# A change to a kernel

A Trainium2 kernel in raw Bass. Each change is traced through the code before it is run; then its result is given, and at the end why.

## The inputs

From the reference program:

~~~python
kernel_name = 'mk_vit_tower_cls_d2_tok_img1024_r4_761f64'
~~~

The reference program's inputs, by name, type and shape:

~~~text
x: float32 [16, 3, 96, 96]
cls_tok: float32 [1, 1, 256]
L0_tok_Wp: float32 [768, 256]
L0_tok_bp: float32 [256]
L0_tok_ln1_g: float32 [768]
L0_tok_ln1_b: float32 [768]
L0_tok_ln2_g: float32 [256]
L0_tok_ln2_b: float32 [256]
L0_attn_Wq: float32 [256, 256]
L0_attn_bq: float32 [256]
L0_attn_Wk: float32 [256, 256]
L0_attn_bk: float32 [256]
L0_attn_Wv: float32 [256, 256]
L0_attn_bv: float32 [256]
L0_attn_Wo: float32 [256, 256]
L0_attn_bo: float32 [256]
L0_ffn_centroids: float32 [8, 256]
L0_ffn_ln_g: float32 [8, 256]
L0_ffn_ln_b: float32 [8, 256]
L0_ffn_w1: float32 [8, 1024, 256]
L0_ffn_b1: float32 [8, 1024]
L0_ffn_w2: float32 [8, 256, 1024]
L0_ffn_b2: float32 [8, 256]
L1_attn_w_q: float32 [256, 256]
L1_attn_w_k: float32 [256, 256]
L1_attn_w_v: float32 [256, 256]
L1_attn_w_o: float32 [256, 256]
L1_ffn_router_w: float32 [256, 8]
L1_ffn_router_b: float32 [8]
L1_ffn_w1: float32 [8, 256, 2048]
L1_ffn_w2: float32 [8, 1024, 256]
~~~

## The kernel

This version passes the check below. Parts that the changes do not touch are left out, as marked.

~~~python
from contextlib import ExitStack
import numpy as np
import concourse.bass as bass
from concourse import mybir
P = 128
IMAGES, CHANNELS, SIDE, PATCH = 16, 3, 96, 16
GRID = SIDE // PATCH
SEQ = GRID * GRID + 1
TOKENS = IMAGES * SEQ
TILES = -(-TOKENS // P)
ROWS = TILES * P
D = 256
DC = D // P
PD = PATCH * PATCH * CHANNELS
PC = PD // P
HEADS, HD = 16, 16
PAIRS = IMAGES // 2
PW = 2 * SEQ
HALF = TOKENS // 2
QPAD = 64
EXPERTS, FF = 8, 1024
FC = FF // P
WIN = P
WINDOWS = (TOKENS - EXPERTS) // WIN + EXPERTS
MIN_WINDOWS = -(-TOKENS // WIN)
DUMP = WINDOWS * WIN
SLOTS = DUMP + P
EPS = 1e-5
SCALE = HD ** -0.5
NEG = -1e30
WARM_MATMULS = 16
HALF_EVEN = 12582912.0
# ... lines 33 to 35 left out
ALU = mybir.AluOpType
ACT = mybir.ActivationFunctionType
AX = mybir.AxisListType
def constant_columns():
    p = np.arange(P)[:, None]
    token = np.arange(ROWS).reshape(TILES, P).T
    inv_freq = 1.0 / 10000.0 ** (np.arange(0, HD, 2, dtype=np.float32) / HD)
    angle = np.outer(np.arange(SEQ, dtype=np.float32), inv_freq.astype(np.float32))
    freq = (np.arange(P) % HD) // 2
    sign = np.where(np.arange(P) % 2 == 0, -1.0, 1.0)[:, None]
    q = np.arange(P) % QPAD
# ... lines 47 to 51 left out
    tables = {
# ... lines 53 to 56 left out
        "causal": np.tile(causal, (1, 8)),
        "head4": ((p // HD) % 4 == np.arange(4)[None, :]),
        "head2": ((p // SEQ) == (np.arange(D)[None, :] // HD) % 2),
        "of_image": (image[:, :, None] == np.arange(IMAGES)).reshape(P, -1),
        "is_patch": is_patch,
# ... lines 62 to 76 left out
    where, at = {}, 0
    for name, table in tables.items():
        where[name] = (at, at + table.shape[1])
        at += table.shape[1]
    join = lambda ts: np.concatenate([np.asarray(t, np.float32) for t in ts.values()], 1)
    return join(tables), join(row_tables), where
CONST, CONST_ROWS, CONST_AT = constant_columns()
CONST_FIRST = P + TILES
def vit_tower(nc, xp, cls_ln2b, Wp, ln1, bp, ln2_g, const, const_rows, wa0, ba0, wo0, bo0, cent, w1_0, w2_0, par_0, b2_0,
              wa1, router, router_b, w1_1, w2_1, out):
    with ExitStack() as ctx:
        def sb(name, shape, dt=F32):
            return ctx.enter_context(nc.sbuf_tensor(name, shape, dt))
        def sem(name):
            return ctx.enter_context(nc.semaphore(name))
        slots_in = nc.dram_tensor("slots_in", [SLOTS, D], F32)
        slots_out = nc.dram_tensor("slots_out", [SLOTS, D], F32)
        cst = sb("cst", [P, CONST.shape[1]])
        def table(name, rows=P):
            a, b = CONST_AT[name]
            return cst[0:rows, a:b]
        cst_rows = sb("cst_rows", CONST_ROWS.shape)
        image_of, patch_row = cst_rows[:, 0:ROWS], cst_rows[0:2, ROWS:2 * ROWS]
        ident = table("ident")
        identb = sb("identb", [P, P], BF16)
        causal_b = sb("causal_b", [P, 8 * SEQ], BF16)
        patches = sb("patches", [P, TILES, PD])
        wide = sb("wide", [P, IMAGES * D])
        patchT = wide[:, 0:PC * ROWS].rearrange("p (c n) -> p c n", n=ROWS)
        vD = wide[0:PW].rearrange("p (i d) -> p i d", d=D)
        wp_s = sb("wp_s", [P, PC, D])
        ln1_s = sb("ln1_s", [P, 2, PC])
# ... lines 109 to 156 left out
        kM = sb("kM", [P, 2, DC, 2, 4, SEQ])
        vM = sb("vM", [PW, 2, 2, D])
        sc = sb("sc", [P, 2, 2, 8 * SEQ])
        prob = sb("prob", [P, 2, HEADS, SEQ])
        smax = sb("smax", [P, 2, 2, 8])
        srec = sb("srec", [P, DC * PW])
        pT = sb("pT", [PW, 2, 8, P])
        lg = sb("lg", [P, TILES, EXPERTS])
        lmax = sb("lmax", [P, TILES])
# ... lines 166 to 193 left out
        psum = ctx.enter_context(nc.psum_tensor("psum", [P, 8, 512], F32))
        block = None
        S = {}
        def s(name):
            if name not in S:
                S[name] = sem(name)
            return S[name]
        class Chain:
            def __init__(self, eng, name):
                self.eng, self.sem, self.n, self.base = eng, s(name), 0, 0
            def __call__(self, ins):
                ins.then_inc(self.sem, 1)
                self.n += 1
                self.eng.wait_ge(self.sem, self.base + self.n)
            def post(self, ins):
                ins.then_inc(self.sem, 1)
                self.n += 1
                return self.n
            def until(self, ticket):
                self.eng.wait_ge(self.sem, ticket)
            def loop(self, index, per):
                self.start, self.per = self.n, per
                self.base = index * per
            def again(self, offset):
                self.n = self.start + offset
            def end(self, count):
                self.base, self.n = 0, self.start + count
        for name in ("dve_own", "act_own", "pool_own"):
            s(name)
        def loads(sp):
# ... lines 224 to 230 left out
            for dst, src in ((bp_s, bp), (ln2g_s, ln2_g)):
                sp.dma_start(dst[:], src.rearrange("(a d) -> a d", a=1).to_broadcast([P, D])).then_inc(s("in_rows"), 16)
            sp.dma_start(cls_s[:], cls_ln2b[:]).then_inc(s("in_rows"), 16)
            sp.dma_start(cst[:, CONST_FIRST:], const[:, CONST_FIRST:]).then_inc(s("in_const"), 16)
# ... lines 235 to 237 left out
            sp.dma_start(wo0_s[:], wo0[:]).then_inc(s("in_attn0"), 16)
            sp.dma_start(bo0_s[:], bo0.rearrange("(a d) -> a d", a=1).to_broadcast([P, D])).then_inc(s("in_attn0"), 16)
            sp.dma_start(cent_s[:], cent[:]).then_inc(s("in_moe0"), 16)
            sp.dma_start(wa1_s[:], wa1[:]).then_inc(s("in_attn1"), 16)
            sp.dma_start(router_s[:], router[:]).then_inc(s("in_moe1"), 16)
            sp.dma_start(routerb_s[:], router_b.rearrange("(a d) -> a d", a=1).to_broadcast([P, EXPERTS])).then_inc(s("in_moe1"), 16)
            sp.wait_ge(s("zeros"), 1)
            for slots in (slots_in, slots_out):
                sp.dma_start(slots[:, :].rearrange("(w p) d -> p w d", p=P),
                             zero[:].rearrange("p (o d) -> p o d", o=1).to_broadcast([P, SLOTS // P, D])).then_inc(s("slots_zeroed"), 16)
        ZEROED = 32
        def norm_vector(dve, do, src, dst, eps_done, prepare=None):
# ... lines 250 to 266 left out
        EMBED_STAGES = ([("patch", 0), ("patch", 1), ("patch_norm", 0), ("patch", 2), ("patch_norm", 1), ("patch", 3),
# ... lines 268 to 270 left out
        POWERS_OF = {"patch": 0, "y": 1, "h": 2}
        NORMS = 3 * TILES
        EMBED_POWERS = [stage for stage in EMBED_STAGES if stage[0] in POWERS_OF]
        def embed_vector(dve, do):
# ... lines 275 to 278 left out
            def mean_of(kind, i):
                return mv3[:, POWERS_OF[kind], i, 0:1]
            def rstd_of(kind, i):
                return rstd3[:, POWERS_OF[kind], i:i + 1]
            def statistics(kind, i, src, groups=1):
                width = src.shape[-1] // groups
                for g in range(groups):
                    counted = do.post(nc.vector.bn_stats(stats[:, i, g, :], src[:, g * width:(g + 1) * width]))
                do.until(counted)
                do(nc.vector.bn_aggr(mv3[:, POWERS_OF[kind], i, :], stats[:, i, 0:groups, :]))
                nc.vector.tensor_scalar(veps3[:, POWERS_OF[kind], i:i + 1], mv3[:, POWERS_OF[kind], i, 1:2], EPS, None,
                                        ALU.add).then_inc(s("veps_ready"), 1)
            def power_done(kind, i):
                dve.wait_ge(s("rstd_ready"), EMBED_POWERS.index((kind, i)) + 1)
            for stage, i in EMBED_STAGES:
# ... lines 294 to 310 left out
                elif stage == "h":
                    if i == 0:
                        dve.wait_ge(s("in_const"), 32)
                    power_done("y", i)
                    do(nc.vector.tensor_tensor(rstd_of("y", i), rstd_of("y", i), table("is_patch")[:, i:i + 1], ALU.mult))
                    do(nc.vector.scalar_tensor_tensor(out=xd[:, i, :], in0=x[:, i, :], scalar=mean_of("y", i), in1=ln2g_s[:],
                                                      op0=ALU.subtract, op1=ALU.mult))
# ... lines 318 to 331 left out
        def embed_gpsimd(pool):
            pool.wait_ge(s("in_first"), 16)
            for n, (kind, i) in enumerate(EMBED_POWERS):
                k = POWERS_OF[kind]
                pool.wait_ge(s("veps_ready"), n + 1)
                nc.gpsimd.tensor_tensor(rstd3[:, k, i:i + 1], veps3[:, k, i:i + 1], table("minus_half")[:, 0:1],
                                        ALU.pow).then_inc(s("rstd_ready"), 1)
        def two_banks(c):
            b = 2 * (c % 2)
            return psum[:, b:b + 2, :].rearrange("p b n -> p (b n)")[:, 0:ROWS]
        def patch_banks(i):
            b = 2 * (i % 2)
            return psum[:, b:b + 2, :].rearrange("p b n -> p (b n)")[:, 0:PD]
        def tile_bank(i):
            return psum[:, i, 0:D]
        def embed_scalar(act, do):
            act.wait_ge(s("in_embed"), 32)
            for c in range(PC):
                nc.scalar.activation(wpg_s[:, c, :], wp_s[:, c, :], ACT.Copy, scale=ln1_s[:, 0, c:c + 1]).then_inc(s("wpg_ready"), 1)
            act.wait_ge(s("in_first"), 16)
            nc.scalar.activation(identb[:], ident, ACT.Copy)
            for i in range(TILES):
                if i == 1:
                    for c in range(PC):
                        nc.scalar.activation(ln1b_s[:, c, :], ident, ACT.Identity, scale=0.0,
                                             bias=ln1_s[:, 1, c:c + 1]).then_inc(s("ln1b_ready"), 1)
                act.wait_ge(s("patchT_ps"), i + 1)
                nc.scalar.activation(patchT[:, :, i * P:(i + 1) * P], patch_banks(i).rearrange("p (c n) -> p c n", n=P),
                                     ACT.Copy).then_inc(s("patchT"), 1)
            act.wait_ge(s("in_const"), 32)
            nc.scalar.activation(causal_b[:], table("causal"), ACT.Copy).then_inc(s("identb_ready"), 1)
        def embed_tensor(pe):
            def turn(i):
                pe.wait_ge(s("patch_normed"), i + 1)
                if i >= 2:
                    pe.wait_ge(s("patchT"), i - 1)
                for c in range(PC):
                    last = nc.tensor.transpose(patch_banks(i)[:, c * P:(c + 1) * P], patches[:, i, c * P:(c + 1) * P], ident)
                last.then_inc(s("patchT_ps"), 1)
            def embed(i):
                pe.wait_ge(s("patchT"), i + 1)
                if i == 0:
                    pe.wait_ge(s("wpg_ready"), PC)
                if i >= 2:
                    pe.wait_ge(s("y_read"), i - 1)
                for c in range(PC):
                    last = nc.tensor.matmul(psum[:, 4 + i % 2, 0:D], patchT[:, c, i * P:(i + 1) * P], wpg_s[:, c, :],
                                            start=(c == 0), stop=(c == PC - 1))
                last.then_inc(s("y_ps"), 1)
            def row_constants(i):
                if i >= 2:
                    pe.wait_ge(s("h_made"), i - 1)
                nc.tensor.matmul(psum[:, 6 + i % 2, 0:D], patch_row[:, i * P:(i + 1) * P], cls_s[:],
                                 start=True, stop=True).then_inc(s("cls_ps"), 1)
# ... lines 386 to 410 left out
        def turn_tensor(pe, src, normed, turned):
            for i in range(TILES):
                pe.wait_ge(s("x_normed"), normed * TILES + i + 1)
                for c in range(DC):
                    last = nc.tensor.transpose(psum[:, i, c * P:(c + 1) * P], src[:, i, c * P:(c + 1) * P], ident)
                last.then_inc(s("turned_ps"), 1)
        def turn_scalar(act, dst, turned):
            for i in range(TILES):
                act.wait_ge(s("turned_ps"), turned * TILES + i + 1)
                nc.scalar.activation(dst[:, :, i * P:(i + 1) * P], psum[:, i, 0:DC * P].rearrange("p (c n) -> p c n", n=P),
                                     ACT.Copy).then_inc(s("turned"), 1)
        def bank(b, parts=P):
            return psum[0:parts, b, :]
        def reused(engine, semaphore, count):
            if not (isinstance(count, int) and count <= 0):
                engine.wait_ge(semaphore, count)
        def keep_warm(pe, b, count):
            for _ in range(count):
                nc.tensor.matmul(bank(b)[:, 0:8 * SEQ], identb[:], causal_b[:], start=True, stop=True)
        def attention(layer):
            done = layer * PAIRS
            read = layer * (PAIRS + 2) + 2
            L = f"_a{layer}"
            src = xT if layer == 0 else xTb
            weights = wa0_s if layer == 0 else wq1_s
            Q, K, V = (0, 1, 4) if layer == 0 else (0, 1, 2)
            halves = range(2)
            values = [("v", V, c, half) for half in halves for c in range(DC)]
            def queries_keys(half):
                groups = (Q, Q + 2, K, K + 2) if layer == 0 else (Q, K)
                return [("qk", g, c, half) for c in range(DC) for g in groups]
            by_key = [("t", p) for p in range(PAIRS)]
            units = values + queries_keys(0) + by_key + queries_keys(1)
            def read_count(upto, kind):
                return sum(unit[0] == kind for unit in units[:upto + 1])
            def unit_psum(n, parts=P):
                return psum[0:parts, n % 8, :]
            def project_tensor(pe):
                for n, unit in enumerate(units):
# ... lines 450 to 452 left out
                    if unit[0] == "t":
                        p = unit[1]
                        pe.wait_ge(s("v_read" + L), DC * (p // (PAIRS // 2) + 1))
                        for j in range(2):
                            for c in range(DC):
                                last = nc.tensor.transpose(
                                    unit_psum(n, PW)[:, j * D + c * P:j * D + (c + 1) * P],
                                    vT[:, c, 2 * p + j, :, :].rearrange("p o k -> p (o k)"), ident)
                    else:
# ... lines 462 to 466 left out
            def values_twice(c, half):
                return vT[:, c, half * IMAGES // 2:(half + 1) * IMAGES // 2, :, :]
            def twice(tokens):
                return tokens.rearrange("p (i o k) -> p i o k", o=1, k=SEQ).to_broadcast([P, IMAGES // 2, 2, SEQ])
            def project_vector(dve):
                count = 0
                for n, unit in enumerate(units):
# ... lines 474 to 482 left out
                    if layer == 0:
                        turn, part = count // 2, count % 2
                        reused(dve, s("rotated"), turn - 1)
                        images = lambda a: a.rearrange("p (i k) -> p i k", k=SEQ)
                        nc.vector.scalar_tensor_tensor(
                            out=images(sc[:, turn % 2, part, :]), in0=images(unit_psum(n)[:, 0:HALF]), scalar=ba0_s[:, g, c:c + 1],
                            in1=table("sin" if part else "cos").rearrange("p (o k) -> p o k", o=1).to_broadcast([P, IMAGES // 2, SEQ]),
                            op0=ALU.add, op1=ALU.mult).then_inc(s("qk_read" + L), 1)
                    else:
# ... lines 492 to 495 left out
            def project_gpsimd(pool):
                if layer == 0:
                    turn = 0
                    for unit in units:
                        if unit[0] == "qk" and unit[1] in (Q, K):
                            _, g, c, half = unit
                            dst = qr if g == Q else kr
                            pool.wait_ge(s("qk_read" + L), 2 * turn + 2)
                            nc.gpsimd.tensor_tensor(dst[:, c, half * HALF:(half + 1) * HALF], sc[:, turn % 2, 0, :],
                                                    sc[:, turn % 2, 1, :], ALU.add).then_inc(s("rotated"), 1)
                            turn += 1
                            if turn == 2 * DC:
                                first_spreads(pool)
            def first_spreads(pool):
                pool.wait_ge(s("rotated") if layer == 0 else s("qk_read" + L), 2 * DC)
                spread_gpsimd(pool, 0, 0)
                spread_gpsimd(pool, 1, 1)
            def project_scalar(act):
                for n, unit in enumerate(units):
                    if unit[0] == "v" and layer == 0:
                        _, g, c, half = unit
                        act.wait_ge(s("unit" + L), n + 1)
                        nc.scalar.activation(values_twice(c, half), twice(unit_psum(n)[:, 0:HALF]), ACT.Identity,
                                             bias=ba0_s[:, 4, c:c + 1]).then_inc(s("v_read" + L), 1)
                    if unit[0] == "t":
                        p = unit[1]
                        act.wait_ge(s("unit" + L), n + 1)
                        nc.scalar.activation(vD[:, 2 * p:2 * p + 2, :], unit_psum(n, PW).rearrange("p (j d) -> p j d", d=D),
                                             ACT.Copy).then_inc(s("t_read" + L), 1)
            def scores_psum(buf):
                return psum[:, 2 * buf:2 * buf + 2, 0:8 * SEQ]
            def scores_tensor(pe, p, buf):
                pe.wait_ge(s("kM_ready"), done + p + 1)
                if not early(p):
                    pe.wait_ge(s("sc_read"), done + p - 1)
                if layer == 1:
                    keep_warm(pe, 2 * buf, 4)
                for c in range(DC):
                    columns = slice(c * 4 * SEQ, (c + 1) * 4 * SEQ)
                    for j in range(2):
                        rows = slice(64 * j, 64 * j + QPAD)
                        for r in range(2):
                            if layer == 0:
                                nc.tensor.matmul(bank(2 * buf + r)[rows, columns], identb[:, rows], causal_b[:, columns],
                                                 start=True, stop=False)
                            last = nc.tensor.matmul(bank(2 * buf + r)[rows, columns], qW[64 * r:64 * r + 64, buf, c, j, :],
                                                    kM[64 * r:64 * r + 64, buf, c, j, :, :].rearrange("p a k -> p (a k)"),
                                                    start=(layer == 1), stop=True)
                last.then_inc(s("sc_ps"), 1)
            def early(p):
                return isinstance(p, int) and p < 2
            def turn_probs_tensor(pe, p, buf):
                pe.wait_ge(s("exp"), done + p + 1)
                if not (isinstance(p, int) and p == 0):
                    pe.wait_ge(s("pT_ready"), done + p)
                for g in range(8):
                    last = nc.tensor.transpose(bank(4 + g // 4, PW)[:, (g % 4) * P:(g % 4 + 1) * P],
                                               prob[:, buf, 2 * g:2 * g + 2, :].rearrange("p a k -> p (a k)"), ident)
                last.then_inc(s("pT_ps"), 1)
            def output_tensor(pe, p, buf):
                pe.wait_ge(s("pT_ready"), done + p + 1)
                pe.wait_ge(s("vM_ready"), done + p + 1)
                dst = bank(6 + buf)
                for g in range(8):
                    r, c, hp = g // 4, (g // 2) % 2, g % 2
                    row = 64 * r + 32 * hp
                    for j in range(2):
                        nc.tensor.matmul(dst[row:row + 32, c * PW + j * SEQ:c * PW + (j + 1) * SEQ],
                                         vM[:, buf, j, c * P + row:c * P + row + 32],
                                         pT[:, buf, g, 64 * j:64 * j + SEQ], start=True, stop=True, tile_position=(0, row))
                    last = nc.tensor.matmul(dst[row:row + 32, (DC + c) * PW:(DC + c + 1) * PW], table("head2", PW)[:, 0:2 * HD],
                                            pT[:, buf, g, :].rearrange("p (j q) -> p j q", j=2)[:, :, 0:SEQ],
                                            start=True, stop=True, tile_position=(0, row))
                last.then_inc(s("o_ps"), 1)
            def tensor(pe):
                pe.wait_ge(s("identb_ready"), 1)
                project_tensor(pe)
                for kind in ("qk", "t", "v"):
                    pe.wait_ge(s(f"{kind}_read" + L), read_count(len(units), kind))
                if layer == 1:
                    keep_warm(pe, 6, 8)
                scores_tensor(pe, 0, 0)
                scores_tensor(pe, 1, 1)
                if layer == 1:
                    keep_warm(pe, 6, 10)
                turn_probs_tensor(pe, 0, 0)
                with pe.Fori(1, PAIRS // 2) as u:
                    for b in range(2):
                        p = u * 2 + b
                        scores_tensor(pe, p, b)
                        turn_probs_tensor(pe, p - 1, 1 - b)
                        output_tensor(pe, p - 2, b)
                def finish(i):
                    pe.wait_ge(s("o_read"), read + min(PAIRS, -(-(i + 1) * P // PW)))
                    if i == TILES - 1:
                        pe.wait_ge(s("pT_ready"), done + PAIRS)
                    for c in range(DC):
                        if layer == 0:
                            last = nc.tensor.matmul(tile_bank(i), oT[:, c, i * P:(i + 1) * P], wo0_s[:, c, :], start=(c == 0), stop=(c == DC - 1))
                        else:
                            last = nc.tensor.transpose(tile_bank(i)[:, c * P:(c + 1) * P], oT[:, c, i * P:(i + 1) * P], ident)
                    last.then_inc(s("finished" + L), 1)
                pe.wait_ge(s("sc_read"), done + PAIRS - 1)
                finish(0)
                finish(1)
                turn_probs_tensor(pe, PAIRS - 1, 1)
                keep_warm(pe, 3, 6)
                output_tensor(pe, PAIRS - 2, 0)
                finish(2)
                keep_warm(pe, 3, 6)
                output_tensor(pe, PAIRS - 1, 1)
                finish(3)
                finish(4)
            def softmax_vector(dve, p, buf):
                heads = lambda a: a.rearrange("p r (n k) -> p r n k", k=SEQ)
                dve.wait_ge(s("sc_ps"), done + p + 1)
                nc.vector.reduce_max(smax[:, buf], heads(scores_psum(buf)), AX.X).then_inc(s("smax"), 1)
                dve.wait_ge(s("smax"), done + p + 1)
                if not early(p):
                    dve.wait_ge(s("exp"), done + p - 1)
                nc.vector.tensor_tensor(heads(sc[:, buf]), heads(scores_psum(buf)),
                                        smax[:, buf].rearrange("p r (n o) -> p r n o", o=1).to_broadcast([P, 2, 8, SEQ]),
                                        ALU.subtract).then_inc(s("sc_read"), 1)
            def output_vector(dve, p, buf):
                dve.wait_ge(s("o_ps"), done + p + 1)
                nc.vector.reciprocal(srec[:], bank(6 + buf)[:, DC * PW:2 * DC * PW]).then_inc(s("srec"), 1)
                dve.wait_ge(s("srec"), done + p + 1)
                dst = oT[:, :, bass.ds(p * PW, PW)]
                raw = bank(6 + buf)[:, 0:DC * PW].rearrange("p (c n) -> p c n", n=PW)
                rec = srec[:].rearrange("p (c n) -> p c n", n=PW)
                if layer == 0:
                    nc.vector.tensor_tensor(dst, raw, rec, ALU.mult).then_inc(s("o_read"), 1)
                else:
                    nc.vector.scalar_tensor_tensor(out=dst, in0=raw, scalar=wmean[:, 2:3], in1=rec, op0=ALU.mult,
                                                   op1=ALU.mult).then_inc(s("o_read"), 1)
                dve.wait_ge(s("o_read"), read + p + 1)
            def vector(dve, do):
                project_vector(dve)
                if layer == 0:
                    dve.wait_ge(s("rotated"), 4 * DC)
                for p in range(2):
                    softmax_vector(dve, p, p)
                    nc.vector.memset(srec[:, 0:1], 0.0).then_inc(s("o_read"), 1)
                dve.wait_ge(s("o_read"), read)
                with dve.Fori(1, PAIRS // 2) as u:
                    for b in range(2):
                        p = u * 2 + b
                        softmax_vector(dve, p, b)
                        output_vector(dve, p - 2, b)
                output_vector(dve, PAIRS - 2, 0)
                output_vector(dve, PAIRS - 1, 1)
            def spread_gpsimd(pool, p, buf):
                if not early(p):
                    pool.wait_ge(s("sc_ps"), done + p - 1)
                pair = lambda a: a[:, :, bass.ds(p * PW, PW)].rearrange("p c (j k) -> p c j k", k=SEQ)
                nc.gpsimd.tensor_copy(qW[:, buf, :, :, 0:SEQ], pair(qr))
                for c in range(DC):
                    last = nc.gpsimd.tensor_tensor(
                        kM[:, buf, c, :, :, :],
                        kr[:, c, bass.ds(p * PW, PW)].rearrange("p (j o k) -> p j o k", o=1, k=SEQ).to_broadcast([P, 2, 4, SEQ]),
                        table("head4").rearrange("p (o a u) -> p o a u", o=1, u=1).to_broadcast([P, 2, 4, SEQ]), ALU.mult)
                last.then_inc(s("kM_ready"), 1)
            def mask_values_gpsimd(pool, p, buf):
                pool.wait_ge(s("o_read"), read + p - 1)
                nc.gpsimd.tensor_tensor(vM[:, buf, :, :], vD[:, bass.ds(p * 2, 2), :],
                                        table("head2", PW).rearrange("p (o d) -> p o d", o=1).to_broadcast([PW, 2, D]),
                                        ALU.mult).then_inc(s("vM_ready"), 1)
            def gpsimd(pool):
                project_gpsimd(pool)
                if layer == 1:
                    first_spreads(pool)
                pool.wait_ge(s("rotated") if layer == 0 else s("qk_read" + L), 4 * DC)
                pool.wait_ge(s("t_read" + L), PAIRS)
                mask_values_gpsimd(pool, 0, 0)
                with pool.Fori(1, PAIRS // 2) as u:
                    for b in range(2):
                        p = u * 2 + b
                        spread_gpsimd(pool, p, b)
                        mask_values_gpsimd(pool, p - 1, 1 - b)
                mask_values_gpsimd(pool, PAIRS - 1, 1)
            def scalar(act):
                def step(p, buf):
                    act.wait_ge(s("sc_read"), done + p + 1)
                    if not early(p):
                        act.wait_ge(s("pT_ps"), done + p - 1)
                    nc.scalar.activation(prob[:, buf].rearrange("p n k -> p (n k)"), sc[:, buf].rearrange("p r n -> p (r n)"), ACT.Exp,
                                         scale=SCALE if layer == 0 else qk_scale[:, 0:1]).then_inc(s("exp"), 1)
                    act.wait_ge(s("pT_ps"), done + p + 1)
                    if not early(p):
                        act.wait_ge(s("o_ps"), done + p - 1)
                    nc.scalar.activation(pT[:, buf], psum[0:PW, 4:6, :].rearrange("p b (g n) -> p (b g) n", n=P),
                                         ACT.Copy).then_inc(s("pT_ready"), 1)
                project_scalar(act)
                step(0, 0)
                step(1, 1)
                with act.Fori(1, PAIRS // 2) as u:
                    for b in range(2):
                        step(u * 2 + b, b)
            return tensor, vector, gpsimd, scalar
        attn0 = attention(0)
        attn1 = attention(1)
        def moe(layer):
            L = f"_m{layer}"
            F1 = FF * (1 + layer)
            w1, w2 = (w1_0, w2_0) if layer == 0 else (w1_1, w2_1)
            logit_w = cent_s if layer == 0 else router_s
            HC = F1 // P
            def load_count(engine):
                return engine.value_load(winexp_i[0:1, WINDOWS + 1:WINDOWS + 2], min_val=MIN_WINDOWS, max_val=WINDOWS)
            def load_pairs(engine):
                return engine.value_load(winexp_i[0:1, WINDOWS + 2:WINDOWS + 3], min_val=-(-MIN_WINDOWS // 2), max_val=WINDOWS // 2)
            def load_seconds(engine):
                return engine.value_load(winexp_i[0:1, WINDOWS + 3:WINDOWS + 4], min_val=MIN_WINDOWS // 2, max_val=WINDOWS // 2)
            def windows(engine, body, before=None):
                engine.wait_ge(s("table" + L), 1)
                count = load_count(engine)
                pairs = load_pairs(engine)
                if before is not None:
                    before()
                body(0, 0)
                body(0, 1)
                with engine.Fori(1, pairs) as u:
                    body(u, 0)
                    with engine.If(u * 2 + 1 < count):
                        body(u, 1)
                return count
            def logits_tensor(pe):
                pe.wait_ge(s("in_moe0" if layer == 0 else "in_moe1"), 16 if layer == 0 else 32)
                for i in range(TILES):
                    pe.wait_ge(s("turned"), (1 + layer) * TILES + i + 1)
                    for c in range(DC):
                        last = nc.tensor.matmul(bank(7)[:, i * EXPERTS:(i + 1) * EXPERTS], xT[:, c, i * P:(i + 1) * P],
                                                logit_w[:, c, :], start=(c == 0), stop=(c == DC - 1))
                last.then_inc(s("logits" + L), 1)
                pe.wait_ge(s("hot" + L), 1)
                nc.tensor.matmul(bank(5)[:, 0:EXPERTS], table("earlier"), mine[:], start=True, stop=True)
                nc.tensor.matmul(bank(6)[:, 0:EXPERTS], table("ones"), mine[:], start=True, stop=True).then_inc(s("ranks" + L), 1)
                keep_warm(pe, 4, 3 * WARM_MATMULS // 2)
            def route_vector(dve, do):
                T8 = [P, TILES, EXPERTS]
                per_expert = lambda a: a.rearrange("p (o e) -> p o e", o=1).to_broadcast(T8)
                per_row = lambda a: a.rearrange("p (t o) -> p t o", o=1).to_broadcast(T8)
                dve.wait_ge(s("logits" + L), 1)
                logits = bank(7)[:, 0:TILES * EXPERTS].rearrange("p (t e) -> p t e", e=EXPERTS)
                if layer == 0:
                    do(nc.vector.reduce_max(lmax[:], logits, AX.X))
                    ranked, top = logits, lmax
                    nc.vector.tensor_copy(gate[:], lmax[:]).then_inc(s("gate_in" + L), 1)
                else:
                    do(nc.vector.tensor_tensor(lg[:], logits, per_expert(routerb_s[:]), ALU.add))
                    do(nc.vector.reduce_max(lmax[:], lg[:], AX.X))
                    nc.vector.tensor_tensor(lexp[:], lg[:], per_row(lmax[:]), ALU.subtract).then_inc(s("gate_in" + L), 1)
                    dve.wait_ge(s("gate_exp" + L), 1)
                    do(nc.vector.reduce_max(lmax[:], lexp[:], AX.X))
                    ranked, top = lexp[:], lmax
                do(nc.vector.tensor_tensor(r1[:], ranked, per_row(top[:]), ALU.is_equal))
                do(nc.vector.tensor_tensor(r1[:], r1[:], per_expert(table("first")), ALU.mult))
                do(nc.vector.reduce_max(rsmall[:], r1[:], AX.X))
                do(nc.vector.tensor_tensor(hot[:], r1[:], per_row(rsmall[:]), ALU.is_equal))
                do(nc.vector.tensor_tensor(hot[:], hot[:], per_row(table("valid")), ALU.mult))
                nc.vector.reduce_sum(mine[:], hot[:].rearrange("p t e -> p e t"), AX.X).then_inc(s("hot" + L), 1)
                ct = cmp[:].rearrange("p (t e u) -> p t e u", e=EXPERTS, u=TILES)
                for i in range(TILES):
                    last = do.post(nc.vector.tensor_tensor(
                        ct[:, i], hot[:].rearrange("p u e -> p e u"),
                        table("tiles_before")[:, i * TILES:(i + 1) * TILES].rearrange("p (o u) -> p o u", o=1).to_broadcast([P, EXPERTS, TILES]),
                        ALU.mult))
                do.until(last)
                last = do.post(nc.vector.reduce_sum(rank[:], ct, AX.X))
                if layer == 0:
                    do(nc.vector.tensor_tensor(tokstat[:, :, 0], rstd[:], rstd[:], ALU.mult))
                    do(nc.vector.tensor_tensor(tokstat[:, :, 1], tokstat[:, :, 0], mv[:, :, 1], ALU.mult))
                    nc.vector.tensor_scalar(veps[:], tokstat[:, :, 1], EPS, None, ALU.add).then_inc(s("veps_ready"), 1)
                dve.wait_ge(s("ranks" + L), 1)
                do.until(last)
                c5 = cmp[:, 0:EXPERTS * TILES].rearrange("p (e t) -> p e t", t=TILES)
                do(nc.vector.tensor_tensor(c5, bank(6)[:, 0:EXPERTS].rearrange("p (e o) -> p e o", o=1).to_broadcast([P, EXPERTS, TILES]),
                                           table("full").rearrange("p (o t) -> p o t", o=1).to_broadcast([P, EXPERTS, TILES]), ALU.is_gt))
                ranked_in = do.post(nc.vector.tensor_tensor(rank[:], rank[:], per_expert(bank(5)[:, 0:EXPERTS]), ALU.add))
                do(nc.vector.reduce_sum(nwin[:], c5, AX.X))
                c8 = cmp[:, EXPERTS * TILES:EXPERTS * (TILES + EXPERTS)].rearrange("p (e f) -> p e f", f=EXPERTS)
                do(nc.vector.tensor_tensor(c8, table("upto").rearrange("p (e f) -> p e f", f=EXPERTS),
                                           nwin[:].rearrange("p (o f) -> p o f", o=1).to_broadcast([P, EXPERTS, EXPERTS]), ALU.mult))
                do(nc.vector.reduce_sum(wend[:], c8, AX.X))
                do(nc.vector.tensor_tensor(wbeg[:], wend[:], nwin[:], ALU.subtract))
                do.until(ranked_in)
                do(nc.vector.scalar_tensor_tensor(out=rank[:], in0=per_expert(wbeg[:]), scalar=float(WIN), in1=rank[:],
                                                  op0=ALU.mult, op1=ALU.add))
                do(nc.vector.tensor_tensor(rank[:], rank[:], hot[:], ALU.mult))
                do(nc.vector.reduce_sum(slot_f[:], rank[:], AX.X))
                do(nc.vector.tensor_tensor(slot_f[:], slot_f[:], table("pad_slot"), ALU.add))
                nc.vector.tensor_copy(slot_i[:], slot_f[:]).then_inc(s("slots" + L), 1)
                cw = cmp[:, 0:(WINDOWS + 1) * EXPERTS].rearrange("p (w e) -> p w e", e=EXPERTS)
                do(nc.vector.tensor_tensor(cw, wend[:].rearrange("p (o e) -> p o e", o=1).to_broadcast([P, WINDOWS + 1, EXPERTS]),
                                           table("window").rearrange("p (w o) -> p w o", o=1).to_broadcast([P, WINDOWS + 1, EXPERTS]), ALU.is_le))
                do(nc.vector.reduce_sum(winexp[:, 0:WINDOWS + 1], cw, AX.X))
                clipped = do.post(nc.vector.tensor_scalar(winexp_i[:, 0:WINDOWS + 1], winexp[:, 0:WINDOWS + 1], float(EXPERTS - 1), None, ALU.min))
                count = wend[:, EXPERTS - 1:EXPERTS]
                do.post(nc.vector.tensor_copy(winexp_i[:, WINDOWS + 1:WINDOWS + 2], count))
                do(nc.vector.tensor_scalar(cmp[:, 0:1], count, 0.5, 0.25, ALU.mult, ALU.add))
                do(nc.vector.tensor_scalar(winexp[:, WINDOWS + 2:WINDOWS + 3], cmp[:, 0:1], HALF_EVEN, HALF_EVEN, ALU.add, ALU.subtract))
                do.post(nc.vector.tensor_copy(winexp_i[:, WINDOWS + 2:WINDOWS + 3], winexp[:, WINDOWS + 2:WINDOWS + 3]))
                nc.vector.tensor_tensor(winexp_i[:, WINDOWS + 3:WINDOWS + 4], count,
                                        winexp[:, WINDOWS + 2:WINDOWS + 3], ALU.subtract).then_inc(s("table" + L), 1)
                for i in range(TILES):
                    nc.vector.tensor_scalar(chosen[:, i, :], table("slot"), slot_f[:, i:i + 1], None,
                                            ALU.is_equal).then_inc(s("chosen" + L), 1)
                if layer == 0:
                    dve.wait_ge(s("gate_exp" + L), 1)
                    do(nc.vector.tensor_scalar(gate[:], gate[:], 1.0, None, ALU.add))
                else:
                    do(nc.vector.reduce_sum(gate[:], lexp[:], AX.X))
                do(nc.vector.reciprocal(gate[:], gate[:]))
                if layer == 0:
                    weight_scales_vector(dve, do)
            def route_scalar(act):
                act.wait_ge(s("gate_in" + L), 1)
                if layer == 0:
                    nc.scalar.activation(gate[:], gate[:], ACT.Exp, scale=-1.0).then_inc(s("gate_exp" + L), 1)
                    act.wait_ge(s("rstd_ready"), NORMS + 2)
                    for i in range(TILES):
                        nc.scalar.activation(xd[:, i, :], x[:, i, :], ACT.Copy, scale=rstd[:, i:i + 1]).then_inc(s("inner_normed"), 1)
                else:
                    nc.scalar.activation(lexp[:], lexp[:], ACT.Exp).then_inc(s("gate_exp" + L), 1)
            def dispatch_gpsimd(pool):
# ... lines 821 to 825 left out
                for i in range(TILES):
                    pool.indirect_dma_start(out=slots_in[:, :], out_offset=bass.IndirectOffsetOnAxis(ap=slot_i[:, i:i + 1], axis=0),
                                            in_=rows[:, i, :], in_offset=None).then_inc(s("dispatched" + L), 16)
                def store(u, b):
                    pool.wait_ge(s(f"z_ready{b}" + L), u + 1)
                    pool.dma_start(slots_out[bass.ds((u * 2 + b) * WIN, WIN), :], zw[:, b, :]).then_inc(s(f"z_stored{b}" + L), 16)
                windows(pool, store)
                pairs, seconds = load_pairs(pool), load_seconds(pool)
                pool.wait_ge(s("z_stored0" + L), pairs * 16)
                pool.wait_ge(s("z_stored1" + L), seconds * 16)
                nc.gpsimd.tensor_tensor(stored[:], table("ones")[0:1, 0:1], table("ones")[0:1, 0:1], ALU.mult).then_inc(s("all_stored"), 1)
                pool.wait_ge(s("all_stored"), layer + 1)
                for i in range(TILES):
                    pool.indirect_dma_start(out=z[:, i, :], out_offset=None, in_=slots_out[:, :],
                                            in_offset=bass.IndirectOffsetOnAxis(ap=slot_i[:, i:i + 1], axis=0)).then_inc(s(f"z_back{i}"), 16)
            def following(u, b):
                return (u, 1) if b == 0 else (u + 1, 0)
            def is_first(u):
                return isinstance(u, int) and u == 0
            def weights_sync(sp):
                def expert_of(u, b):
                    return sp.value_load(winexp_i[0:1, bass.ds(u * 2 + b, 1)], min_val=0, max_val=EXPERTS - 1)
                def load_rows(u, b):
                    if not is_first(u):
                        sp.wait_ge(s(f"xw_used{b}" + L), u)
                        sp.dma_start(xw[:, b, :], slots_in[bass.ds((u * 2 + b) * WIN, WIN), :]).then_inc(s(f"xw_in{b}" + L), 16)
                    if layer == 0:
                        e = expert_of(u, b)
                        if not is_first(u):
                            sp.wait_ge(s(f"xwT_ready{b}" + L), u)
                        sp.dma_start(par_s[:, b, 0:2 * DC], par_0[bass.ds(e, 1), :, 0:2 * DC].rearrange("e p n -> (e p) n")).then_inc(s(f"gain_in{b}" + L), 16)
                def load_w1(u, b, e):
                    if not is_first(u):
                        sp.wait_ge(s("hid_ps" + L), (u * 2 + b - 1) * FC)
                    sp.dma_start(w1_s[:, b, 0:DC * F1], w1[bass.ds(e, 1), :, :].rearrange("e p n -> (e p) n")).then_inc(s(f"w1_in{b}" + L), 16)
                def load_w2(u, b, e):
                    if not is_first(u):
                        sp.wait_ge(s(f"w2_used{b}" + L), u)
                    if layer == 0:
                        sp.dma_start(par_s[:, b, 2 * DC:], par_0[bass.ds(e, 1), :, 2 * DC:].rearrange("e p n -> (e p) n")).then_inc(s(f"b1_in{b}" + L), 16)
                    sp.dma_start(w2_s[:, b, :, :].rearrange("p f n -> p (f n)"), w2[bass.ds(e, 1), :, :].rearrange("e p n -> (e p) n")).then_inc(s(f"w2_in{b}" + L), 16)
                    if layer == 0:
                        if not is_first(u):
                            sp.wait_ge(s(f"z_ready{b}" + L), u)
                        sp.dma_start(b2_s[:, b, :], b2_0[bass.ds(e, 1), :].to_broadcast([P, D])).then_inc(s(f"b2_in{b}" + L), 16)
                def load(u, b):
                    if is_first(u):
                        load_rows(u, b)
                    else:
                        load_rows(*following(u, b))
                    e = expert_of(u, b)
                    load_w1(u, b, e)
                    load_w2(u, b, e)
                    if is_first(u) and b == 1:
                        sp.wait_ge(s("dispatched" + L), 16 * TILES)
                        load_rows(1, 0)
                windows(sp, load)
            def turned_rows(b):
                return bank(7 * b)[:, 0:DC * P]
            def expert_tensor(pe):
                def select_rows(b):
                    rows = xd if layer == 0 else x
                    for c in range(DC):
                        for i in range(TILES):
                            last = nc.tensor.matmul(turned_rows(b)[:, c * P:(c + 1) * P], rows[:, i, c * P:(c + 1) * P],
                                                    chosen[:, i, b * WIN:(b + 1) * WIN], start=(i == 0), stop=(i == TILES - 1))
                    last.then_inc(s(f"xw_used{b}" + L), 1)
                def turn_rows(u, b):
                    if is_first(u):
                        return
                    pe.wait_ge(s(f"xw_in{b}" + L), u * 16)
                    pe.wait_ge(s(f"xwT_ready{b}" + L), u)
                    for c in range(DC):
                        last = nc.tensor.transpose(turned_rows(b)[:, c * P:(c + 1) * P], xw[:, b, c * P:(c + 1) * P], ident)
                    last.then_inc(s(f"xw_used{b}" + L), 1)
# ... lines 901 to 920 left out
                def before():
                    pe.wait_ge(s("chosen" + L), TILES)
                    if layer == 0:
                        pe.wait_ge(s("inner_normed"), TILES)
                    select_rows(0)
                    select_rows(1)
                    keep_warm(pe, 4, WARM_MATMULS // 2)
                windows(pe, window, before)
            def expert_vector(dve, do):
# ... lines 930 to 942 left out
                def window(u, b):
# ... lines 944 to 957 left out
                    else:
                        nc.vector.tensor_copy(zw[:, b, :], bank(5 + b)[:, 0:D]).then_inc(s(f"z_ready{b}" + L), 1)
                windows(dve, window, lambda: rows_out(0, 0))
            def expert_scalar(act):
                def window(u, b):
# ... lines 963 to 980 left out
        def quant_weights_scalar(act):
            act.wait_ge(s("in_attn1"), 16)
            act.wait_ge(s("pT_ps"), PAIRS)
            for g in range(4):
                if g > 0:
                    act.wait_ge(s("wsum_ready"), g)
                nc.scalar.activation(prob[:].rearrange("p b n k -> p (b n k)")[:, 0:DC * D].rearrange("p (k n) -> p k n", k=DC),
                                     wa1_s[:, :, g, :], ACT.Abs, accum_out=wsum[:, g:g + 1]).then_inc(s("wsum_ready"), 1)
        def weight_scales_vector(dve, do):
            dve.wait_ge(s("wsum_ps"), 1)
            do(nc.vector.tensor_scalar(wmean[:], bank(5)[:, 8:12], 1.0 / (D * D), 1e-5, ALU.mult, ALU.max))
            do(nc.vector.reciprocal(wscale[:], wmean[:]))
            do(nc.vector.tensor_tensor(qk_scale[:], wmean[:, 0:1], wmean[:, 1:2], ALU.mult))
            do(nc.vector.tensor_scalar(qk_scale[:], qk_scale[:], SCALE, None, ALU.mult))
        def quant_weights_vector(dve, do):
            ab = wscaleabs().rearrange("p (k g n) -> p k g n", k=DC, g=4)
            for g in range(4):
                step = do.post(nc.vector.tensor_scalar(ab[:, :, g, :], wa1_s[:, :, g, :], wscale[:, g:g + 1], HALF_EVEN, ALU.mult, ALU.add))
            do.until(step)
            for g in range(4):
                step = do.post(nc.vector.tensor_scalar(ab[:, :, g, :], ab[:, :, g, :], HALF_EVEN, 1.0, ALU.subtract, ALU.min))
            do.until(step)
            for g in range(4):
                nc.vector.tensor_scalar(wq1_s[:, :, g, :], ab[:, :, g, :], -1.0, None, ALU.max).then_inc(s("wq1_ready"), 1)
        def wscaleabs():
            return wide[:, 0:DC * 4 * D]
        def quant_weights_tensor(pe):
            pe.wait_ge(s("wsum_ready"), 4)
            nc.tensor.matmul(bank(5)[:, 8:12], table("ones"), wsum[:], start=True, stop=True).then_inc(s("wsum_ps"), 1)
        def quant_vector(dve, do, tile, tag, power, whole=None):
            if whole is not None:
# ... lines 1012 to 1069 left out
        def quant_tensor(pe, tag):
# ... lines 1071 to 1075 left out
            for i in range(TILES):
                last = nc.tensor.matmul(bank(7)[0:IMAGES, first:2], table("of_image")[:, i * IMAGES:(i + 1) * IMAGES], stat2[:, i, first:2],
                                        start=(i == 0), stop=(i == TILES - 1))
            last.then_inc(s("img_ps" + tag), 1)
# ... lines 1080 to 1100 left out
        def turned_bf16(i):
            return psum[:, 5 + i % 2, :].bitcast(BF16)[:, 0:DC * P]
        def quant_scalar(act, tag):
            def whole_numbers(i):
                act.wait_ge(s("rounded" + tag), i + 1)
                nc.scalar.activation(xqb[:, i, :], z[:, i, :], ACT.Identity, bias=minus_half_even[:]).then_inc(s("xq" + tag), 1)
            def channel_major(i):
                act.wait_ge(s("xqT_ps" + tag), i + 1)
                nc.scalar.activation(xTb[:, :, i * P:(i + 1) * P], turned_bf16(i).rearrange("p (c n) -> p c n", n=P),
                                     ACT.Copy).then_inc(s("xqT" + tag), 1)
            if tag == "_x1":
                act.wait_ge(s("inverse_x1"), 1)
                nc.scalar.activation(spread[:], inv_s[:].rearrange("p (t o) -> p t o", o=1).to_broadcast([P, TILES, P]),
                                     ACT.Copy).then_inc(s("spread"), 1)
            whole_numbers(0)
            if tag == "_x1":
                act.wait_ge(s("invT_ps"), 1)
                nc.scalar.activation(invT[:], two_banks(0), ACT.Copy).then_inc(s("invT_ready"), 1)
            for i in range(1, TILES):
                whole_numbers(i)
# ... lines 1121 to 1124 left out
        def _(sp):
            loads(sp)
            moe0[4](sp)
            moe1[4](sp)
            for i in range(TILES):
                n = min(P, TOKENS - i * P)
                sp.wait_ge(s("out_ready"), i + 1)
                sp.dma_start(out[i * P:i * P + n, :], h[0:n, i, :]).then_inc(s("out_stored"), 16)
            sp.wait_ge(s("out_stored"), 16 * TILES)
        @block.gpsimd
        def _(pool):
            powers = [NORMS]
            def power():
                pool.wait_ge(s("veps_ready"), powers[0] + 1)
                nc.gpsimd.tensor_tensor(rstd[:], veps[:], table("minus_half"), ALU.pow).then_inc(s("rstd_ready"), 1)
                powers[0] += 1
            embed_gpsimd(pool)
# ... lines 1142 to 1195 left out
        def _(dve):
# ... lines 1197 to 1199 left out
            def add_projection(i):
                dve.wait_ge(s("finished_a0"), i + 1)
                return nc.vector.tensor_tensor(h[:, i, :], tile_bank(i), h[:, i, :], ALU.add)
# ... lines 1203 to 1208 left out
            def add_expert(back):
                def add(i):
                    dve.wait_ge(s(f"z_back{i}"), back)
                    return nc.vector.scalar_tensor_tensor(out=h[:, i, :], in0=z[:, i, :], scalar=gate[:, i:i + 1], in1=h[:, i, :],
                                                          op0=ALU.mult, op1=ALU.add)
                return add
            norm_vector(dve, do, h, x, NORMS + 3, add_expert(16))
            dve.wait_ge(s("x_normed"), 3 * TILES)
            quant_vector(dve, do, lambda i: x[:, i, :], "_x1", NORMS + 4, whole=x[:])
            dve.wait_ge(s("invT_ready"), 1)
            attn1[1](dve, do)
            quant_vector(dve, do, tile_bank, "_o1", NORMS + 5)
            do(nc.vector.tensor_scalar(rsmall[:], inv_s[:], wmean[:, 3:4], None, ALU.mult))
            def add_projection1(i):
                dve.wait_ge(s("y_attn1"), i + 1)
                return nc.vector.scalar_tensor_tensor(out=h[:, i, :], in0=tile_bank(i), scalar=rsmall[:, i:i + 1], in1=h[:, i, :],
                                                      op0=ALU.mult, op1=ALU.add)
# ... lines 1226 to 1232 left out
def kernel(**inputs):
# ... lines 1234 to 1236 left out
    def rows(w):
        return w.reshape(w.shape[0] // P, P, *w.shape[1:]).swapaxes(0, 1)
    def col(v):
        return v.reshape(-1, P).T
# ... lines 1241 to 1249 left out
    f2 = a["L1_ffn_w2"].reshape(EXPERTS, FC, P, D).transpose(0, 2, 1, 3)
    by_expert = lambda v: v.reshape(EXPERTS, -1, P).transpose(0, 2, 1)
    arrays = {
        "xp": rows(xp),
# ... lines 1254 to 1277 left out
    for name, array in arrays.items():
        array = np.ascontiguousarray(array)
        arrays[name] = array
        args[name] = nc.dram_tensor(name, array.shape, mybir.dt.from_np(array.dtype), kind="ExternalInput").ap()
    out = nc.dram_tensor("out", (TOKENS, D), F32, kind="ExternalOutput").ap()
# ... lines 1283 to 1286 left out
~~~

## The check

Each version is built for the chip and then run in the instruction-level simulator with its race detector on. The run must end, and the outputs must be finite and agree with the reference within bounds. A version can fail by a data race, a semaphore race, a deadlock, NaN or inf, wrong values, a read of memory that it has not written, or a refusal by the build. The simulator fills memory that was never written with NaN and refuses most reads of bytes that still belong to an earlier tile.

## Change 1, to the kernel above

~~~diff
--- before.py
+++ after.py
@@ -655,24 +655,22 @@
                         kr[:, c, bass.ds(p * PW, PW)].rearrange("p (j o k) -> p j o k", o=1, k=SEQ).to_broadcast([P, 2, 4, SEQ]),
                         table("head4").rearrange("p (o a u) -> p o a u", o=1, u=1).to_broadcast([P, 2, 4, SEQ]), ALU.mult)
                 last.then_inc(s("kM_ready"), 1)
-            def mask_values_gpsimd(pool, p, buf):
-                pool.wait_ge(s("o_read"), read + p - 1)
-                nc.gpsimd.tensor_tensor(vM[:, buf, :, :], vD[:, bass.ds(p * 2, 2), :],
-                                        table("head2", PW).rearrange("p (o d) -> p o d", o=1).to_broadcast([PW, 2, D]),
-                                        ALU.mult).then_inc(s("vM_ready"), 1)
             def gpsimd(pool):
                 project_gpsimd(pool)
                 if layer == 1:
                     first_spreads(pool)
                 pool.wait_ge(s("rotated") if layer == 0 else s("qk_read" + L), 4 * DC)
-                pool.wait_ge(s("t_read" + L), PAIRS)
-                mask_values_gpsimd(pool, 0, 0)
                 with pool.Fori(1, PAIRS // 2) as u:
                     for b in range(2):
                         p = u * 2 + b
                         spread_gpsimd(pool, p, b)
-                        mask_values_gpsimd(pool, p - 1, 1 - b)
-                mask_values_gpsimd(pool, PAIRS - 1, 1)
+            def mask_values_scalar(act, p, buf):
+                act.wait_ge(s("o_read"), read + p - 1)
+                of_heads = lambda a, odd: a.rearrange("p j (n a d) -> p (j n) a d", a=2, d=HD)[:, :, odd, :]
+                for odd in range(2):
+                    last = nc.scalar.activation(of_heads(vM[:, buf], odd), of_heads(vD[:, bass.ds(p * 2, 2), :], odd), ACT.Copy,
+                                                scale=table("head2", PW)[:, odd * HD:odd * HD + 1])
+                last.then_inc(s("vM_ready"), 1)
             def scalar(act):
                 def step(p, buf):
                     act.wait_ge(s("sc_read"), done + p + 1)
@@ -685,7 +683,9 @@
                         act.wait_ge(s("o_ps"), done + p - 1)
                     nc.scalar.activation(pT[:, buf], psum[0:PW, 4:6, :].rearrange("p b (g n) -> p (b g) n", n=P),
                                          ACT.Copy).then_inc(s("pT_ready"), 1)
+                    mask_values_scalar(act, p, buf)
                 project_scalar(act)
+                act.wait_ge(s("t_read" + L), PAIRS)
                 step(0, 0)
                 step(1, 1)
                 with act.Fori(1, PAIRS // 2) as u:
~~~

### Trace

1. The hunks in order.
 - Hunk 1 removes `mask_values_gpsimd`, its three calls and the pool wait `t_read >= PAIRS`. Pool keeps `project_gpsimd`, `first_spreads`, the wait on `rotated`/`qk_read` and the spreads.
 - Hunk 1 also adds `mask_values_scalar`: a wait on `o_read`, then two ACT Copy instructions from `vD` to `vM[:, buf]`, scaled by a column of `head2`. The second increments `vM_ready`.
 - Hunk 2 calls it at the end of every `step(p, buf)`, and puts `act.wait_ge(s("t_read" + L), PAIRS)` after `project_scalar`.

2. Are the two instructions legal in shape? `vM[:, buf]` is [74, 2, 256], and so is `vD[:, bass.ds(p * 2, 2), :]`. With a=2 and d=16, 256 splits into n=8, a=2, d=16, with n step 32. The j step is 256 = 8·32 in both tensors, so `(j n)` is one dim of 16 with step 32. Indexing `odd` leaves [74, 16, 16] on both sides. Partitions come from dim 0, starting at 0, 74 rows. Both are fp32 SBUF. The scale is [74, 1] in SBUF, and the Trainium skill on ScalarE states that a scale may be a per-partition pointer operand. The only register-held part is the free offset of `vD`. The shapes agree and the build has no visible objection.

3. Is the value the same? `head2[p, d]` is `(p // 37) == (d // 16) % 2`. The old multiply used it per column. For a=odd, every column has `(d // 16) % 2 = odd`. The scale column `odd * HD` is 0 or 16, whose head parity is 0 or 1. Thus rows 0–36 keep even heads and rows 37–73 keep odd heads, as before. The a=0 and a=1 writes together cover all 512 columns of `vM[:, buf]`. Values are `vD * 1` or `vD * 0`. The mask is identical.

4. Is `head2` loaded before ACT reads it? The remainder of `cst` arrives under `in_const`. ACT executes `act.wait_ge(s("in_const"), 32)` in `embed_scalar`, before `causal_b` and before its attention part. The printed `cst` increment is 16; the other load is in left-out lines of `loads`, but 32 is also what the vector engine waits for before `table("is_patch")`. With the printed 16 included, a full 32 needs that DMA complete. This read is closed by that wait.

5. Is `vD` complete when ACT reads it? Its writer is `project_scalar` itself: for p in 0..7, `vD[:, 2 * p:2 * p + 2, :]` with `t_read` +1. ACT issue order alone would not prove a same-engine read after write, so the new wait matters: `t_read + L >= 8`, reached when all eight copies complete. The name is per layer, so layer 1 starts at 0 and also needs its own eight. `p*2` reaches 14, plus 2 is 16 images. In bounds and written.

6. Is the `vM` buffer free when overwritten? For layer 0, `read` = 2. Mask 0 waits 1, mask 1 waits 2; these are the two srec memsets after softmax 0 and 1. Mask 2 waits 3, the increment from `output_vector(0)`, which waited `o_ps >= 1`; output 0 is the PE reader of buffer 0. Mask 7 waits 8, from `output_vector(5)`, the reader of buffer 1. In layer 1, `read` = 12, layer 0 ended at 10, and mask 0 waits 11, after layer 1's softmax 0. All prior PE reads have finished by then. No write-after-read remains open.

7. Does PE see both halves? Only the second Copy increments `vM_ready`. `output_tensor` waits `done + p + 1`. Could the increment come before the first Copy has landed? The Trainium skill describes the ScalarE queue as strict FIFO and says that an update attached to an engine instruction fires on its completion. The second of two Copies on that in-order pipeline finishes after the first, so the count covers both. `vM_ready` has only this one incrementing engine now, eight per layer, so `done` = 8 in layer 1 is right.

8. Does the new wait in ACT's stream create a cycle? First trips:
 - Step 0: exp 0, then `pT_ps >= 1` from turn 0, pT 0, mask 0 needs `o_read` 1. DVE posts it after softmax 0, which needs only `sc_ps` 1.
 - Step 1: exp 1; `pT_ps >= 2` comes from PE at p=2 after scores 2. Scores 2 needs `kM_ready` 3 (pool, after `sc_ps` 1) and `sc_read` 1. Turn 1 needs `exp` 2 and `pT_ready` 1. Then mask 1 needs `o_read` 2, after softmax 1, which needs no ACT result beyond what is posted.
 - PE output 0 needs `pT_ready` 1 and `vM_ready` 1, both done in step 0. DVE then does softmax 2 (`exp` 1) and output 0, giving `o_read` 3.

9. Middle trip, p=4: ACT's exp 4 needs `sc_read` 5. DVE softmax 4 follows output 1, whose `o_ps` 2 needs `vM_ready` 2. PE scores 5 and turn 4 need `exp` 5 and `pT_ready` 4, from earlier steps. Then pT 4 needs `o_ps` 3; PE issues output 2 before scores 5, and it needs `vM_ready` 3 from step 2. Mask 4 needs `o_read` 5 from `output_vector(2)`, behind softmax 4, whose `sc_read` ACT has already seen. Nothing points forward.

10. Last trip: turn 7 follows `finish(0)` and `finish(1)`, needing `o_read` read+2 and read+4, from vector outputs 1 and 3. They need masks 1 and 3, done. Turn 7 needs `exp` 8 and `pT_ready` 7. PE output 6 needs `vM_ready` 7, mask 6, which waits `o_read` read+5 from output 4. Output 7 needs mask 7, which waits read+6 from output 5; `finish(2)` before it needs also read+6. DVE runs outputs 6 and 7 after the loop. ACT's loop ends after step 7, so eight masks are made. The stream drains.

11. Does pool lose an order that it needed? Its `spread_gpsimd(p)` waits `sc_ps >= done + p - 1`, so scores p-2 have finished with `qW` and `kM` of that buffer. In the loop its `qr`/`kr` inputs are covered by `rotated`/`qk_read >= 4 * DC`, kept. Later printed pool work waits on `veps_ready`. Layer 1 spreads wait on `qk_read_a1`, far after layer 0's scores. Left-out pool lines 1142 to 1195 cannot be traced.

12. Does the alias of `vD` with `wide` hold? `quant_weights_vector` writes `wide` through `wscaleabs`. The exact call position is left out; for DVE work placed after attention 0, mask 7 → `vM_ready` 8 → output 7 → `o_ps` → `output_vector(7)` orders every `vD` read before it, the same link as before with ACT as reader. The ACT Copies of odd=0 precede the incrementing ones. Before attention's first `step`, the `t_read` copies write the bytes in both versions.

13. Forecast: no fault is found. The riskiest new access is ACT's read of `vD`, which its own earlier Copies write; `act.wait_ge(s("t_read" + L), PAIRS)` closes it. The riskiest new wait, on `o_read` inside ACT's step, refers only to vector output p-2, whose inputs come from earlier ACT steps. The version is expected to pass; residual doubt lies in left-out lines.

Verdict before the run: it passes the check (chance of passing: 92 in 100).

### Result

The version passed the check.

## Why change 1 passed

A near version failed with a semaphore race:

~~~text
SemaphoreRace: PE (I-1833) waits for semaphore $164 vM_ready >= 1, which can be met by DVE (I-3551) (incremented it to 1) and also by Pool (I-591) (incremented it to 2): on hardware the wait may pass after either.
~~~

From that version to this one:

~~~diff
--- before.py
+++ after.py
@@ -637,6 +637,5 @@
                     softmax_vector(dve, p, p)
                     nc.vector.memset(srec[:, 0:1], 0.0).then_inc(s("o_read"), 1)
-                dve.wait_ge(s("t_read" + L), PAIRS)
-                mask_values(dve, 0, 0)
+                dve.wait_ge(s("o_read"), read)
                 with dve.Fori(1, PAIRS // 2) as u:
                     for b in range(2):
@@ -657,9 +656,4 @@
                         table("head4").rearrange("p (o a u) -> p o a u", o=1, u=1).to_broadcast([P, 2, 4, SEQ]), ALU.mult)
                 last.then_inc(s("kM_ready"), 1)
-            def mask_values(engine, p, buf):
-                engine.wait_ge(s("o_read"), read + p - 1)
-                engine.tensor_tensor(vM[:, buf, :, :], vD[:, bass.ds(p * 2, 2), :],
-                                        table("head2", PW).rearrange("p (o d) -> p o d", o=1).to_broadcast([PW, 2, D]),
-                                        ALU.mult).then_inc(s("vM_ready"), 1)
             def gpsimd(pool):
                 project_gpsimd(pool)
@@ -667,11 +661,15 @@
                     first_spreads(pool)
                 pool.wait_ge(s("rotated") if layer == 0 else s("qk_read" + L), 4 * DC)
-                pool.wait_ge(s("t_read" + L), PAIRS)
                 with pool.Fori(1, PAIRS // 2) as u:
                     for b in range(2):
                         p = u * 2 + b
                         spread_gpsimd(pool, p, b)
-                        mask_values(pool, p - 1, 1 - b)
-                mask_values(pool, PAIRS - 1, 1)
+            def mask_values_scalar(act, p, buf):
+                act.wait_ge(s("o_read"), read + p - 1)
+                of_heads = lambda a, odd: a.rearrange("p j (n a d) -> p (j n) a d", a=2, d=HD)[:, :, odd, :]
+                for odd in range(2):
+                    last = nc.scalar.activation(of_heads(vM[:, buf], odd), of_heads(vD[:, bass.ds(p * 2, 2), :], odd), ACT.Copy,
+                                                scale=table("head2", PW)[:, odd * HD:odd * HD + 1])
+                last.then_inc(s("vM_ready"), 1)
             def scalar(act):
                 def step(p, buf):
@@ -686,5 +684,7 @@
                     nc.scalar.activation(pT[:, buf], psum[0:PW, 4:6, :].rearrange("p b (g n) -> p (b g) n", n=P),
                                          ACT.Copy).then_inc(s("pT_ready"), 1)
+                    mask_values_scalar(act, p, buf)
                 project_scalar(act)
+                act.wait_ge(s("t_read" + L), PAIRS)
                 step(0, 0)
                 step(1, 1)
~~~

The riskiest point is who increments `vM_ready`. PE waits `pe.wait_ge(s("vM_ready"), done + p + 1)`, which is sound only if increments arrive in pair order. After the change all eight per layer come from one engine: `mask_values_scalar(act, p, buf)` stands at the end of `step`, and its `last.then_inc(s("vM_ready"), 1)` is attached to the second of the two Copies. ScalarE is a strict FIFO by the Trainium skill, so count p + 1 means pair p.

The near version split the work: `mask_values(dve, 0, 0)` on DVE and the later pairs on Pool. The message shows the consequence: the wait for `vM_ready >= 1` could be met by DVE's increment or by Pool's. The rule is that an increment which a wait does not count, but which could meet it in place of one that it counts, must be ordered after the wait or after the increments that the wait counts. Pool's mask of pair 1 itself waited `o_read` at `read + p - 1`, that is `read`, which DVE's softmax memsets already gave. Pool's earlier waits, on `rotated` or `qk_read`, `t_read` and `sc_ps`, do not depend on DVE's mask or on PE's wait either, so nothing held it behind that mask or behind that wait.

The moved read of `vD` is kept right by `act.wait_ge(s("t_read" + L), PAIRS)`, and the reuse of `vM` by the `o_read` wait, which for p >= 2 follows output p-2.

On a chip. No chip run of this version is shown, and a pass in the simulator leaves that open.

The trace in hindsight. The forecast was right. Step 7 decided it: one incrementing engine, eight per layer, the increment on the second Copy. Steps 5 and 6 close the data hazards, and steps 8 to 10 the cycles.

Step 6 has a false line: "Mask 7 waits 8, from `output_vector(5)`, the reader of buffer 1." The wait value is 8, but the reader of `vM` buffer 1 is PE's `output_tensor` for pair 5; `output_vector(5)` waits for it through `o_ps` and posts `o_read` 8. The conclusion stands.

Step 9 also has a false line: "PE scores 5 and turn 4 need `exp` 5 and `pT_ready` 4, from earlier steps." Scores 5 waits on `kM_ready` and `sc_read`; turn 4 waits on the other two, and `exp` 5 is posted by step 4 itself, before its wait for `pT_ps` 5. Only `pT_ready` 4 comes from an earlier step. There is still no cycle. Step 13 says that the `o_read` wait refers only to vector output p-2; for pairs 0 and 1 it is met by the `srec` memsets, as step 6 says.

Step 4 rested partly on left-out lines of `loads`, step 11 on left-out pool lines, and step 12 on the unseen call position of `quant_weights_vector`. The pass settles these for the checker only.

To carry over. When work that increments a counted semaphore moves between engines, check that every increment of it is attached to a compute instruction of one in-order engine, or that each increment which a wait does not count, but which could meet it in place of one that it counts, is ordered after that wait or after the increments that it counts, and that the waits guarding its inputs and buffers move with it.
